# A change to a kernel

A Trainium2 kernel in raw Bass. Each change is traced through the code before it is run; then its result is given, and at the end why.

## The inputs

From the reference program:

~~~python
kernel_name = 'mk_conv_seq_d2_conv_nchw256_r4_32205c'
_drawn_inputs = setup_inputs
def setup_inputs(seed: int=0):
    np.random.seed(seed)
    _w = jnp.asarray
    def _rec_inputs():
        import jax
        import jax.numpy as jnp
        _gk = jax.random.key(seed)
        x = -0.000125 + 0.9999 * jax.random.normal(jax.random.fold_in(_gk, 1), (8, 64, 32, 32), jnp.float32)
        return x
    x = _rec_inputs()
    def _L0_conv_setup():
        import jax, jax.numpy as jnp
        import numpy as np
        HEADS = 8
        DIM_HEAD = 32
        EPS = 1e-05
        key = jax.random.key(seed)
        ks = jax.random.split(key, 4)
        dim = 64
        hidden = HEADS * DIM_HEAD
        x = jax.random.normal(ks[0], (8, dim, 32, 32), dtype=jnp.float32)
        g = jnp.ones((1, dim, 1, 1), jnp.float32)
        b = jnp.zeros((1, dim, 1, 1), jnp.float32)
        w_qkv = jax.random.normal(ks[1], (3 * hidden, dim), dtype=jnp.float32) * dim ** (-0.5)
        w_out = jax.random.normal(ks[2], (dim, hidden), dtype=jnp.float32) * hidden ** (-0.5)
        b_out = jnp.zeros((dim,), jnp.float32)
        return {'x': x, 'g': g, 'b': b, 'w_qkv': w_qkv, 'w_out': w_out, 'b_out': b_out}
    _L0_conv_all = _L0_conv_setup()
    _L0_conv_in = {k: v for k, v in _L0_conv_all.items() if k in ('g', 'b', 'w_qkv', 'w_out', 'b_out')}
    del _L0_conv_all
    def _L1_conv_setup():
        import jax, jax.numpy as jnp
        import numpy as np
        from jax import lax
        BN_EPS = 1e-05
        key = jax.random.key(seed)
        k1, k2 = jax.random.split(key)
        B, C, H, Wd = (32, 64, 56, 56)
        x = jax.random.normal(k1, (B, C, H, Wd), dtype=jnp.float32)
        W = jax.random.normal(k2, (C, C, 3, 3), dtype=jnp.float32) * 0.05
        gamma = jnp.ones((C,), dtype=jnp.float32)
        beta = jnp.zeros((C,), dtype=jnp.float32)
        return {'x': x, 'W': W, 'gamma': gamma, 'beta': beta}
    _L1_conv_all = _L1_conv_setup()
    _L1_conv_in = {k: v for k, v in _L1_conv_all.items() if k in ('W', 'gamma', 'beta')}
    del _L1_conv_all
    return {'x': x, 'L0_conv_g': _L0_conv_in['g'], 'L0_conv_b': _L0_conv_in['b'], 'L0_conv_w_qkv': _L0_conv_in['w_qkv'], 'L0_conv_w_out': _L0_conv_in['w_out'], 'L0_conv_b_out': _L0_conv_in['b_out'], 'L1_conv_W': _L1_conv_in['W'], 'L1_conv_gamma': _L1_conv_in['gamma'], 'L1_conv_beta': _L1_conv_in['beta']}
def setup_inputs(seed=0):
    import zlib
    import numpy as np
    out = dict(_drawn_inputs(seed))
    spreads = {'L0_conv_g': (1.0, 0.2),
     'L0_conv_b': (0.0, 0.1),
     'L0_conv_b_out': (0.0, 0.1),
     'L1_conv_gamma': (1.0, 0.2),
     'L1_conv_beta': (0.0, 0.1)}
    factors = {}
    for name, (base, spread) in spreads.items():
        noise = np.random.default_rng([zlib.crc32(name.encode()), seed]).standard_normal(out[name].shape)
        drawn = base * np.exp(spread * noise) if base else spread * noise
        out[name] = jnp.asarray(drawn.astype(out[name].dtype))
    for name, factor in factors.items():
        out[name] = (out[name] * factor).astype(out[name].dtype)
    return out
~~~

## The kernel

This version passes the check below.

~~~python
import concourse.bass as bass
from concourse import mybir
from contextlib import ExitStack
def attention_then_binary_conv(nc, x, ln_g, ln_b, w_qkv, w_out, b_out, conv_w, bn_gamma, bn_beta, out):
    f32, bf16, f16 = mybir.dt.float32, mybir.dt.bfloat16, mybir.dt.float16
    ALU, ACT, AX = mybir.AluOpType, mybir.ActivationFunctionType, mybir.AxisListType
    B, C, H, W = x.shape
    P = 128
    N = H * W
    HID = w_out.shape[1]
    DH = 32
    HEADS = HID // DH
    NT = HID // P
    HPT = P // DH
    PAIRS = B // 2
    BANK = 512
    HALVES = N // BANK
    UNITS = PAIRS * HALVES
    CH = N // P
    CPB = CH // HALVES
    TAPS = conv_w.shape[2] * conv_w.shape[3]
    ROWS = H // HALVES
    SCALE = float(DH) ** -0.5
    LN_EPS = BN_EPS = 1e-5
    LAST = B - 1
    OUT_PARTS = [(0, slice(0, N), False), (1, slice(0, BANK), False), (1, slice(BANK, N), True),
                 (2, slice(0, N), False), (3, slice(0, BANK), True), (3, slice(BANK, N), False)]
    AFFINE = [(0, slice(0, N)), (1, slice(0, N)), (2, slice(0, N)), (3, slice(0, BANK)), (3, slice(BANK, N))]
    AFFINE_OF = [1, 2, 2, 3, 4, 5]
    WARM = 7
    x_d = x.rearrange("(q b) c h w -> q (b c) (h w)", b=2)
    out_d = out.rearrange("(q b) c h w -> q (b c) (h w)", b=2)
    w_d = w_qkv.rearrange("(k t p) i -> k p t i", k=3, p=P)
    with ExitStack() as ctx:
        def sb(name, shape, dt=f32):
            return ctx.enter_context(nc.sbuf_tensor(name, shape, dt))
        def sem(name):
            return ctx.enter_context(nc.semaphore(name))
        ident = sb("ident", [P, P])
        ident_bf = sb("ident_bf", [P, P], bf16)
        mean_mat = sb("mean_mat", [P, P])
        center_mat = sb("center_mat", [P, P])
        fold = sb("fold", [P, 2, C])
        fold_neg = sb("fold_neg", [P, 2, C])
        unfold = sb("unfold", [P, P])
        eps = sb("eps", [P, 1])
        wk_in = sb("wk_in", [P, NT, 2, C])
        wq_in = sb("wq_in", [P, NT, 2, C])
        wv_in = sb("wv_in", [P, NT, 2, C])
        wo_in = sb("wo_in", [C, HID])
        wc_in = sb("wc_in", [C, C * TAPS])
        vec_rows = sb("vec_rows", [5, 2, C])
        vec = sb("vec", [P, 6])
        G_, B_, BO_, GA_, BE_, BS_ = range(6)
        wk_hi = sb("wk_hi", [P, NT, P], bf16)
        wk_lo = sb("wk_lo", [P, NT, P], bf16)
        wo_heads = sb("wo_heads", [P, NT, HPT, C])
        u_all = sb("u_all", [P, HEADS, C])
        wc_sign = sb("wc_sign", [C, TAPS, 2, C], bf16)
        wc_t = sb("wc_t", [P, 2, 6, C], bf16)
        X = sb("X", [P, PAIRS, N])
        XN = sb("XN", [P, PAIRS, N])
        sq = sb("sq", [P, 2, BANK])
        lnv = sb("lnv", [P, 2, BANK])
        rstd = sb("rstd", [P, 2, BANK])
        x_hi = sb("x_hi", [P, 2, N], bf16)
        x_lo = sb("x_lo", [P, 2, N], bf16)
        S = sb("S", [P, B, N], bf16)
        XT = sb("XT", [P, B, CH, 2, C], bf16)
        E = sb("E", [P, NT, N])
        et_hi = sb("et_hi", [P, NT, N], bf16)
        et_lo = sb("et_lo", [P, NT, N], bf16)
        negmax = sb("negmax", [P, NT])
        Z = sb("Z", [P, B, NT])
        rz = sb("rz", [P, NT])
        PT = sb("PT", [P, NT, P])
        R = sb("R", [P, NT, C])
        MM = sb("MM", [P, B, 2, C], bf16)
        SG = sb("SG", [P, B, H + 2, W + 2], bf16)
        Y = sb("Y", [P, N], f16)
        ST = sb("ST", [P, PAIRS, HALVES, 6])
        MV = sb("MV", [P, 2])
        FS = sb("FS", [P, 3])
        tiny = sb("tiny", [P, 6])
        ps = ctx.enter_context(nc.psum_tensor("ps", [P, 8, BANK], f32))
        def banks(a, n=2):
            return ps[:, a:a + n, :].rearrange("p a n -> p (a n)")
        pc = [ps[:, n, :] for n in range(4)]
        pv = [ps[:, 4, :], ps[:, 5, :]]
        xt_ps = [ps[:, 6, :].bitcast(bf16), ps[:, 7, :].bitcast(bf16)]
        k_ps = [banks(0), banks(2)]
        t_ps = [ps[:, 4, :], ps[:, 5, :]]
        d_ps = ps[:, 6, 0:NT * P]
        r_ps = ps[:, 7, 0:NT * C]
        m_ps = ps[:, 7, 256:256 + P]
        f_ps = [banks(0), banks(2)]
        c_ps = [banks(4), banks(6), banks(0), banks(2)]
        fs_ps = ps[:, 4, 0:3]
        two = range(2)
        x_loaded = [sem(f"x_loaded{n}") for n in range(PAIRS + 1)]
        wk_loaded, wo_loaded, wc_loaded = sem("wk_loaded"), sem("wo_loaded"), sem("wc_loaded")
        wv_loaded, wq_loaded = sem("wv_loaded"), sem("wq_loaded")
        vec_loaded, vec_ready = sem("vec_loaded"), sem("vec_ready")
        ident_zeroed, ident_ready, mats_ready = sem("ident_zeroed"), sem("ident_ready"), sem("mats_ready")
        heads_zeroed, wct_zeroed = sem("heads_zeroed"), sem("wct_zeroed")
        dve_const = sem("dve_const")
        wkt_done, wot_done, ct_done, u_done = sem("wkt_done"), sem("wot_done"), sem("ct_done"), sem("u_done")
        wkh_ready, wkl_ready, heads_ready, u_ready, wct_ready = (
            sem("wkh_ready"), sem("wkl_ready"), sem("heads_ready"), sem("u_ready"), sem("wct_ready"))
        wsign_ready = sem("wsign_ready")
        centered, squared, var_done, lnv_ready, rstd_ready = (
            sem("centered"), sem("squared"), sem("var_done"), sem("lnv_ready"), sem("rstd_ready"))
        scaled, hi_ready, lo_ready, xt_done = sem("scaled"), sem("hi_ready"), sem("lo_ready"), sem("xt_done")
        stacked = [sem(f"stacked{q}") for q in range(PAIRS)]
        xt_kept = [sem(f"xt_kept{s}") for s in two]
        k_ready = [sem(f"k_ready{t}") for t in two]
        max_ready = [sem(f"max_ready{t}") for t in two]
        exp_ready = [sem(f"exp_ready{t}") for t in two]
        et_done = [sem(f"et_done{h}") for h in two]
        eth_ready = [sem(f"eth_ready{h}") for h in two]
        etl_ready = [sem(f"etl_ready{h}") for h in two]
        d_done = [sem(f"d_done{t}") for t in two]
        pt_ready, r_done, rz_ready, r_ready, m_done, mm_ready = (
            sem("pt_ready"), sem("r_done"), sem("rz_ready"), sem("r_ready"), sem("m_done"), sem("mm_ready"))
        f_done = [sem(f"f_done{s}") for s in two]
        x1_ready = sem("x1_ready")
        sg_ready = sem("sg_ready")
        conv_done = sem("conv_done")
        y_ready = sem("y_ready")
        st_ready = sem("st_ready")
        mv_ready, fold_done, bn_step, bn_act, affine_ready = (
            sem("mv_ready"), sem("fold_done"), sem("bn_step"), sem("bn_act"), sem("affine_ready"))
        t_ready = sem("t_ready")
        o_dve, o_pool = sem("o_dve"), sem("o_pool")
        stored = sem("stored")
        sg_zeroed = sem("sg_zeroed")
        shifted = [sem(f"shifted{q}") for q in range(PAIRS)]
        block = ctx.enter_context(nc.Block())
        @block.sync
        def _(sp):
            for h in range(HALVES):
                sp.dma_start(X[:, 0, h * BANK:(h + 1) * BANK], x_d[0, :, h * BANK:(h + 1) * BANK]
                             ).then_inc(x_loaded[h], 16)
            for i, v in enumerate((ln_g.rearrange("a c h w -> a (c h w)"), ln_b.rearrange("a c h w -> a (c h w)"),
                                   b_out.unsqueeze(0), bn_gamma.unsqueeze(0), bn_beta.unsqueeze(0))):
                sp.dma_start(vec_rows[i:i + 1], v.unsqueeze(1).broadcast_to([1, 2, C])).then_inc(vec_loaded, 16)
            for q in range(1, PAIRS):
                sp.dma_start(X[:, q, :], x_d[q]).then_inc(x_loaded[q + 1], 16)
            for q in range(PAIRS):
                sp.wait_ge(hi_ready, 2 * q + 2)
                sp.dma_start(S[0:C, q * 2, :], x_hi[0:C, q % 2, :]).then_inc(stacked[q], 16)
                sp.dma_start(S[C:P, q * 2 + 1, :], x_hi[C:P, q % 2, :]).then_inc(stacked[q], 16)
                sp.wait_ge(lo_ready, 2 * q + 2)
                sp.dma_start(S[C:P, q * 2, :], x_lo[0:C, q % 2, :]).then_inc(stacked[q], 16)
                sp.dma_start(S[0:C, q * 2 + 1, :], x_lo[C:P, q % 2, :]).then_inc(stacked[q], 16)
            for q in range(PAIRS):
                sp.wait_ge(sg_ready, 2 * q + 2)
                sp.dma_start(SG[C:P, 2 * q, 0:H + 1, :], SG[0:C, 2 * q, 1:H + 2, :]).then_inc(shifted[q], 16)
                sp.dma_start(SG[0:C, 2 * q + 1, 0:H + 1, :], SG[C:P, 2 * q + 1, 1:H + 2, :]).then_inc(shifted[q], 16)
            for n, (q, part, by_pool) in enumerate(OUT_PARTS):
                sp.wait_ge(o_pool if by_pool else o_dve, sum(1 for m in OUT_PARTS[:n + 1] if m[2] == by_pool))
                sp.dma_start(out_d[q, :, part], XN[:, q, part]).then_inc(stored, 16)
            sp.wait_ge(stored, 16 * len(OUT_PARTS))
        @block.gpsimd
        def _(pool):
            nc.gpsimd.memset(ident[:], 0.0).then_inc(ident_zeroed, 1)
            pool.wait_ge(ident_zeroed, 1)
            nc.gpsimd.affine_select(out=ident[:], in_=ident[:], compare_op=ALU.not_equal, fill=1.0, base=0,
                                    pattern=[[-1, P]], channel_multiplier=1).then_inc(ident_ready, 1)
            for d in two:
                pool.dma_start(wk_in[:, :, d, :], w_d[1]).then_inc(wk_loaded, 16)
            pool.dma_start(wo_in[:], w_out).then_inc(wo_loaded, 16)
            pool.dma_start(wc_in[:], conv_w.rearrange("o i h w -> o (i h w)")).then_inc(wc_loaded, 16)
            for d in two:
                pool.dma_start(wv_in[:, :, d, :], w_d[2]).then_inc(wv_loaded, 16)
            for d in two:
                pool.dma_start(wq_in[:, :, d, :], w_d[0]).then_inc(wq_loaded, 16)
            nc.gpsimd.memset(SG[:, :, 0:H + 2:H + 1, :], 0.0).then_inc(sg_zeroed, 1)
            pool.wait_ge(sg_zeroed, 1)
            nc.gpsimd.memset(SG[:, :, :, 0:W + 2:W + 1], 0.0).then_inc(sg_zeroed, 1)
            for n, (q, part, by_pool) in enumerate(OUT_PARTS):
                if by_pool:
                    pool.wait_ge(t_ready, AFFINE_OF[n])
                    nc.gpsimd.tensor_tensor(XN[:, q, part], XN[:, q, part], X[:, q, part], ALU.add
                                            ).then_inc(o_pool, 1)
        @block.scalar
        def _(act):
            nc.scalar.preload_act_table_set("natural_log_exp_and_others")
            def square(n):
                act.wait_ge(centered, n + 1)
                if n >= 2:
                    act.wait_ge(var_done, n - 1)
                nc.scalar.activation(sq[:, n % 2, :], pc[n % 4], ACT.Square).then_inc(squared, 1)
            def inverse_std(n):
                act.wait_ge(var_done, n + 1)
                nc.scalar.activation(lnv[:, n % 2, :], pv[n % 2], ACT.Ln, bias=eps[:, 0:1]).then_inc(lnv_ready, 1)
                act.wait_ge(lnv_ready, n + 1)
                if n >= 2:
                    act.wait_ge(scaled, n - 1)
                nc.scalar.activation(rstd[:, n % 2, :], lnv[:, n % 2, :], ACT.Exp, scale=-0.5).then_inc(rstd_ready, 1)
            def keep_xt(n):
                q, h = n // HALVES, n % HALVES
                act.wait_ge(xt_done, n + 1)
                nc.scalar.copy(XT[:, 2 * q:2 * q + 2, h * CPB:(h + 1) * CPB].rearrange("p b k e c -> p (k e) b c"),
                               xt_ps[n % 2].rearrange("p (k b c) -> p k b c", b=2, c=C)).then_inc(xt_kept[n % 2], 1)
            act.wait_ge(dve_const, 1)
            square(0)
            square(1)
            inverse_std(0)
            act.wait_ge(wot_done, 1)
            act.wait_ge(heads_zeroed, 1)
            for g in range(HPT):
                rows = slice(g * DH, (g + 1) * DH)
                nc.scalar.copy(wo_heads[rows, :, g, :], ps[rows, 7, 0:NT * C].rearrange("p (t c) -> p t c", c=C)
                               ).then_inc(heads_ready, 1)
            for n in range(UNITS):
                if n > 0:
                    inverse_std(n)
                if n + 2 < UNITS:
                    square(n + 2)
                if n == 1:
                    act.wait_ge(wc_loaded, 16)
                    for d in two:
                        nc.scalar.activation(wc_sign[:, :, d, :].rearrange("o t i -> o i t"),
                                             wc_in[:].rearrange("o (i t) -> o i t", t=TAPS), ACT.Sign
                                             ).then_inc(wsign_ready, 1)
                    act.wait_ge(u_done, 1)
                    nc.scalar.activation(u_all[:].rearrange("p h c -> p (h c)"), ps[:, 7, :], ACT.Copy, scale=SCALE
                                         ).then_inc(u_ready, 1)
                if n >= 2 and n % 2 == 0:
                    keep_xt(n - 2)
            def exp(b, t):
                act.wait_ge(max_ready[t], b + 1)
                if not isinstance(b, int) or b:
                    act.wait_ge(et_done[1], b * 2 + t - 1)
                nc.scalar.activation(E[:, t, :], k_ps[t], ACT.Exp, bias=negmax[:, t:t + 1],
                                     accum_out=Z[:, bass.ds(b, 1), t]).then_inc(exp_ready[t], 1)
            def split_hi(b, t):
                for h in two:
                    act.wait_ge(et_done[h], b * 2 + t + 1)
                    act.wait_ge(d_done[t], b)
                    nc.scalar.copy(et_hi[:, t, h * BANK:(h + 1) * BANK], t_ps[h]).then_inc(eth_ready[h], 1)
            def keep_pt(b):
                act.wait_ge(d_done[1], b + 1)
                act.wait_ge(r_done, b)
                nc.scalar.copy(PT[:].rearrange("p t c -> p (t c)"), d_ps).then_inc(pt_ready, 1)
            def act_step(b):
                split_hi(b, 0)
                exp(b, 1)
                keep_pt(b - 1)
                split_hi(b, 1)
                exp(b + 1, 0)
            exp(0, 0)
            keep_xt(UNITS - 3)
            split_hi(0, 0)
            keep_xt(UNITS - 2)
            keep_xt(UNITS - 1)
            exp(0, 1)
            split_hi(0, 1)
            exp(1, 0)
            act_step(1)
            with act.Fori(2, LAST) as b:
                act_step(b)
            def signs(q):
                act.wait_ge(sg_zeroed, 2)
                act.wait_ge(x1_ready, q + 1)
                for d in two:
                    half = slice(d * C, d * C + C)
                    nc.scalar.activation(SG[half, 2 * q + d, 1:H + 1, 1:W + 1],
                                         X[half, q, :].rearrange("p (h w) -> p h w", h=H),
                                         ACT.Sign).then_inc(sg_ready, 1)
            def keep_y(h):
                act.wait_ge(conv_done, h + 1)
                nc.scalar.copy(Y[:, h * BANK:(h + 1) * BANK], c_ps[0][:, h * BANK:(h + 1) * BANK]).then_inc(y_ready, 1)
            split_hi(LAST, 0)
            exp(LAST, 1)
            keep_pt(LAST - 1)
            split_hi(LAST, 1)
            signs(0)
            keep_pt(LAST)
            signs(1)
            signs(2)
            keep_y(0)
            keep_y(1)
            signs(3)
            act.wait_ge(bn_step, 2)
            nc.scalar.activation(tiny[:, 1:2], tiny[:, 0:1], ACT.Ln, bias=eps[:, 0:1]).then_inc(bn_act, 1)
            act.wait_ge(bn_act, 1)
            nc.scalar.activation(tiny[:, 2:3], tiny[:, 1:2], ACT.Exp, scale=-0.5).then_inc(bn_act, 1)
            act.wait_ge(affine_ready, 1)
            for q, part in AFFINE:
                src = Y[:, part] if q == 0 else c_ps[q][:, part]
                nc.scalar.activation(XN[:, q, part], src, ACT.Identity, bias=tiny[:, 5:6], scale=tiny[:, 3:4]
                                     ).then_inc(t_ready, 1)
        @block.vector
        def _(dve):
            nc.vector.memset(mean_mat[:], 0.0).then_inc(mats_ready, 1)
            nc.vector.memset(eps[:], LN_EPS).then_inc(dve_const, 1)
            dve.wait_ge(mats_ready, 1)
            for d in two:
                nc.vector.memset(mean_mat[d * C:d * C + C, d * C:d * C + C], 1.0 / C).then_inc(mats_ready, 1)
            dve.wait_ge(ident_ready, 1)
            dve.wait_ge(mats_ready, 3)
            nc.vector.tensor_tensor(center_mat[:], ident[:], mean_mat[:], ALU.subtract).then_inc(mats_ready, 1)
            nc.vector.tensor_copy(ident_bf[:], ident[:]).then_inc(dve_const, 1)
            nc.vector.tensor_tensor(unfold[:, 0:C], ident[:, 0:C], ident[:, C:P], ALU.add).then_inc(dve_const, 1)
            dve.wait_ge(dve_const, 3)
            for d in two:
                nc.vector.tensor_scalar(fold[:, d, :], unfold[:, 0:C], 0.5, None, ALU.mult).then_inc(dve_const, 1)
                nc.vector.tensor_scalar(fold_neg[:, d, :], unfold[:, 0:C], -0.5, None, ALU.mult).then_inc(dve_const, 1)
            dve.wait_ge(dve_const, 7)
            nc.vector.tensor_tensor(unfold[:], ident[:], fold[:].rearrange("p d c -> p (d c)"),
                                    ALU.subtract).then_inc(dve_const, 1)
            nc.vector.memset(wo_heads[:], 0.0).then_inc(heads_zeroed, 1)
            nc.vector.memset(wc_t[:], 0.0).then_inc(wct_zeroed, 1)
            def normalise(n):
                q, h = n // HALVES, n % HALVES
                part = slice(h * BANK, (h + 1) * BANK)
                dve.wait_ge(rstd_ready, n + 1)
                nc.vector.scalar_tensor_tensor(XN[:, q, part], pc[n % 4], vec[:, G_:G_ + 1], rstd[:, n % 2, :],
                                               op0=ALU.mult, op1=ALU.mult).then_inc(scaled, 1)
                dve.wait_ge(scaled, n + 1)
                if n >= 4:
                    dve.wait_ge(xt_done, n - 3)
                    dve.wait_ge(stacked[q - 2], 64)
                nc.vector.tensor_scalar(x_hi[:, q % 2, part], XN[:, q, part], vec[:, B_:B_ + 1], None, ALU.add
                                        ).then_inc(hi_ready, 1)
                dve.wait_ge(hi_ready, n + 1)
                nc.vector.scalar_tensor_tensor(x_lo[:, q % 2, part], XN[:, q, part], vec[:, B_:B_ + 1],
                                               x_hi[:, q % 2, part], op0=ALU.add, op1=ALU.subtract
                                               ).then_inc(lo_ready, 1)
            def keep_xt(n):
                q, h = n // HALVES, n % HALVES
                dve.wait_ge(xt_done, n + 1)
                nc.vector.tensor_copy(XT[:, 2 * q:2 * q + 2, h * CPB:(h + 1) * CPB]
                                      .rearrange("p b k e c -> p (k e) b c"),
                                      xt_ps[n % 2].rearrange("p (k b c) -> p k b c", b=2, c=C)
                                      ).then_inc(xt_kept[1], 1)
            def row_max(b, t):
                dve.wait_ge(k_ready[t], b + 1)
                nc.vector.tensor_reduce(negmax[:, t:t + 1], k_ps[t], AX.X, ALU.max, negate=True
                                        ).then_inc(max_ready[t], 1)
            dve.wait_ge(wkt_done, 1)
            nc.vector.tensor_copy(vec[:, 0:5], ps[:, 6, NT * P:NT * P + 5]).then_inc(vec_ready, 1)
            nc.vector.tensor_copy(wk_hi[:].rearrange("p t c -> p (t c)"), ps[:, 6, 0:NT * P]).then_inc(wkh_ready, 1)
            dve.wait_ge(wkh_ready, 1)
            nc.vector.tensor_tensor(wk_lo[:].rearrange("p t c -> p (t c)"), ps[:, 6, 0:NT * P],
                                    wk_hi[:].rearrange("p t c -> p (t c)"), ALU.subtract).then_inc(wkl_ready, 1)
            dve.wait_ge(vec_ready, 1)
            nc.vector.tensor_tensor(vec[:, BS_:BS_ + 1], vec[:, B_:B_ + 1], vec[:, BO_:BO_ + 1], ALU.add
                                    ).then_inc(vec_ready, 1)
            for n in range(UNITS):
                normalise(n)
                if n == 1:
                    dve.wait_ge(ct_done, 1)
                    dve.wait_ge(wct_zeroed, 1)
                    taps = xt_ps[0][:, 0:TAPS * C].rearrange("p (r k c) -> p r k c", r=3, c=C)
                    for d in two:
                        own, ahead = slice(d * C, d * C + C), slice(C - d * C, P - d * C)
                        nc.vector.tensor_copy(wc_t[own, d, 0:3, :], taps[own, 0]).then_inc(wct_ready, 1)
                        nc.vector.tensor_copy(wc_t[ahead, d, 0:3, :], taps[ahead, 1]).then_inc(wct_ready, 1)
                        nc.vector.tensor_copy(wc_t[ahead, d, 3:6, :], taps[ahead, 2]).then_inc(wct_ready, 1)
                if n >= 3 and n % 2 and n < UNITS - 1:
                    keep_xt(n - 2)
                if n == UNITS - 3:
                    row_max(0, 0)
            def split_lo(b, t):
                for h in two:
                    dve.wait_ge(eth_ready[h], b * 2 + t + 1)
                    dve.wait_ge(d_done[t], b)
                    nc.vector.tensor_tensor(et_lo[:, t, h * BANK:(h + 1) * BANK], t_ps[h],
                                            et_hi[:, t, h * BANK:(h + 1) * BANK], ALU.subtract
                                            ).then_inc(etl_ready[h], 1)
            def divide_r(b):
                dve.wait_ge(exp_ready[1], b + 1)
                dve.wait_ge(exp_ready[0], b + 1)
                nc.vector.reciprocal(rz[:], Z[:, bass.ds(b, 1), :].rearrange("p b t -> p (b t)")).then_inc(rz_ready, 1)
                dve.wait_ge(rz_ready, b + 1)
                dve.wait_ge(r_done, b + 1)
                dve.wait_ge(m_done, b)
                for t in range(NT):
                    nc.vector.tensor_scalar(R[:, t, :], r_ps[:, t * C:(t + 1) * C], rz[:, t:t + 1], None,
                                            ALU.mult).then_inc(r_ready, 1)
            def split_m(b):
                dve.wait_ge(m_done, b + 1)
                hi, lo = (MM[:, bass.ds(b, 1), e, :].rearrange("p b c -> p (b c)") for e in two)
                nc.vector.tensor_scalar(hi, m_ps[:, 0:C], 1.0, None, ALU.mult).then_inc(mm_ready, 1)
                dve.wait_ge(mm_ready, b * 2 + 1)
                nc.vector.tensor_tensor(lo, m_ps[:, 0:C], hi, ALU.subtract).then_inc(mm_ready, 1)
            def dve_step(b, prev=True, pprev=True):
                row_max(b, 1)
                if pprev:
                    split_m(b - 2)
                split_lo(b, 0)
                row_max(b + 1, 0)
                split_lo(b, 1)
                if prev:
                    divide_r(b - 1)
            dve_step(0, prev=False, pprev=False)
            dve_step(1, pprev=False)
            with dve.Fori(2, LAST) as b:
                dve_step(b)
            def add_input(q):
                dve.wait_ge(f_done[q % 2], q // 2 + 1)
                nc.vector.scalar_tensor_tensor(X[:, q, :], f_ps[q % 2], vec[:, BS_:BS_ + 1], XN[:, q, :],
                                               op0=ALU.add, op1=ALU.add).then_inc(x1_ready, 1)
            def statistics(q, h):
                part = slice(h * BANK, (h + 1) * BANK)
                if q == 0:
                    dve.wait_ge(y_ready, h + 1)
                else:
                    dve.wait_ge(conv_done, HALVES * q + h + 1)
                nc.vector.bn_stats(ST[:, q, h, :], Y[:, part] if q == 0 else c_ps[q][:, part]).then_inc(st_ready, 1)
            row_max(LAST, 1)
            split_m(LAST - 2)
            split_lo(LAST, 0)
            add_input(0)
            split_lo(LAST, 1)
            divide_r(LAST - 1)
            add_input(1)
            add_input(2)
            split_m(LAST - 1)
            divide_r(LAST)
            split_m(LAST)
            add_input(3)
            for q in range(PAIRS):
                for h in range(HALVES):
                    statistics(q, h)
            dve.wait_ge(st_ready, PAIRS * HALVES)
            nc.vector.bn_aggr(MV[:], ST[:].rearrange("p q h e -> p (q h e)")).then_inc(mv_ready, 1)
            dve.wait_ge(fold_done, 1)
            nc.vector.tensor_copy(FS[:], fs_ps).then_inc(bn_step, 1)
            dve.wait_ge(bn_step, 1)
            nc.vector.scalar_tensor_tensor(tiny[:, 0:1], FS[:, 2:3], FS[:, 2:3], FS[:, 1:2], op0=ALU.mult,
                                           op1=ALU.add).then_inc(bn_step, 1)
            dve.wait_ge(bn_act, 2)
            nc.vector.tensor_tensor(tiny[:, 3:4], tiny[:, 2:3], vec[:, GA_:GA_ + 1], ALU.mult).then_inc(bn_step, 1)
            dve.wait_ge(bn_step, 3)
            nc.vector.scalar_tensor_tensor(tiny[:, 5:6], FS[:, 0:1], tiny[:, 3:4], vec[:, BE_:BE_ + 1], op0=ALU.mult,
                                           op1=ALU.add).then_inc(affine_ready, 1)
            for n, (q, part, by_pool) in enumerate(OUT_PARTS):
                if not by_pool:
                    dve.wait_ge(t_ready, AFFINE_OF[n])
                    nc.vector.tensor_tensor(XN[:, q, part], XN[:, q, part], X[:, q, part], ALU.add
                                            ).then_inc(o_dve, 1)
        @block.tensor
        def _(pe):
            def center(n):
                q, h = n // HALVES, n % HALVES
                pe.wait_ge(x_loaded[n if q == 0 else q + 1], 16)
                if n >= 4:
                    pe.wait_ge(scaled, n - 3)
                nc.tensor.matmul(pc[n % 4], center_mat[:], X[:, q, h * BANK:(h + 1) * BANK], start=True, stop=True
                                 ).then_inc(centered, 1)
            def variance(n):
                pe.wait_ge(squared, n + 1)
                if n >= 2:
                    pe.wait_ge(lnv_ready, n - 1)
                nc.tensor.matmul(pv[n % 2], mean_mat[:], sq[:, n % 2, :], start=True, stop=True
                                 ).then_inc(var_done, 1)
            def transpose_x(n):
                q, h = n // HALVES, n % HALVES
                pe.wait_ge(lo_ready, n + 1)
                if n >= 2:
                    pe.wait_ge(xt_kept[n % 2], n // 2)
                for k in range(CPB):
                    for e, src in enumerate((x_hi, x_lo)):
                        last = nc.tensor.transpose(xt_ps[n % 2][:, (2 * k + e) * P:(2 * k + e + 1) * P],
                                                   src[:, q % 2, (h * CPB + k) * P:(h * CPB + k + 1) * P],
                                                   ident_bf[:])
                last.then_inc(xt_done, 1)
            def keys(b, t):
                pe.wait_ge(exp_ready[t], b)
                for w, first in ((wk_hi, True), (wk_lo, False)):
                    for h in two:
                        last = nc.tensor.matmul(k_ps[t][:, h * BANK:(h + 1) * BANK], w[:, t, :],
                                                S[:, bass.ds(b, 1), h * BANK:(h + 1) * BANK]
                                                .rearrange("p b n -> p (b n)"), start=first, stop=not first)
                last.then_inc(k_ready[t], 1)
            pe.wait_ge(mats_ready, 3)
            for _ in range(WARM):
                nc.tensor.matmul(ps[:, 7, 0:P], mean_mat[:], mean_mat[:], start=True, stop=True)
            pe.wait_ge(mats_ready, 4)
            center(0)
            center(1)
            pe.wait_ge(wo_loaded, 16)
            for t in range(NT):
                last = nc.tensor.transpose(ps[:, 7, t * C:(t + 1) * C], wo_in[:, t * P:(t + 1) * P], ident[0:C, 0:C])
            last.then_inc(wot_done, 1)
            variance(0)
            pe.wait_ge(vec_loaded, 80)
            nc.tensor.transpose(ps[:, 6, NT * P:NT * P + 5], vec_rows[:].rearrange("v d c -> v (d c)"),
                                ident[0:5, 0:5])
            pe.wait_ge(wk_loaded, 32)
            for t in range(NT):
                last = nc.tensor.transpose(ps[:, 6, t * P:(t + 1) * P], wk_in[:, t].rearrange("p d i -> p (d i)"),
                                           ident[:])
            last.then_inc(wkt_done, 1)
            variance(1)
            center(2)
            for n in range(UNITS):
                if n > 1:
                    variance(n)
                if n + 3 < UNITS:
                    center(n + 3)
                if n == 0:
                    pe.wait_ge(wv_loaded, 32)
                    pe.wait_ge(heads_ready, HPT)
                    for t in range(NT):
                        last = nc.tensor.matmul(ps[:, 7, t * HPT * C:(t + 1) * HPT * C],
                                                wv_in[:, t].rearrange("p d i -> p (d i)"),
                                                wo_heads[:, t].rearrange("p h c -> p (h c)"), start=True, stop=True)
                    last.then_inc(u_done, 1)
                if n == 1:
                    pe.wait_ge(wsign_ready, 2)
                    pe.wait_ge(dve_const, 2)
                    pe.wait_ge(wkl_ready, 1)
                    for k in range(TAPS):
                        last = nc.tensor.transpose(xt_ps[0][:, k * C:(k + 1) * C],
                                                   wc_sign[:, k].rearrange("o d i -> o (d i)"), ident_bf[0:C, 0:C])
                    last.then_inc(ct_done, 1)
                if n == 2:
                    pe.wait_ge(wct_ready, 6)
                    pe.wait_ge(u_ready, 1)
                if n == UNITS - 1:
                    pe.wait_ge(wkl_ready, 1)
                    pe.wait_ge(stacked[0], 64)
                    pe.wait_ge(scaled, UNITS - 2)
                    keys(0, 0)
                if n >= 2:
                    transpose_x(n - 2)
            def transpose_e(b, t):
                pe.wait_ge(exp_ready[t], b + 1)
                for h in two:
                    pe.wait_ge(etl_ready[h], b * 2 + t)
                    for k in range(CPB):
                        last = nc.tensor.transpose(t_ps[h][:, k * P:(k + 1) * P],
                                                   E[:, t, (h * CPB + k) * P:(h * CPB + k + 1) * P], ident[:])
                    last.then_inc(et_done[h], 1)
            def context(b, t):
                if t == 0:
                    pe.wait_ge(pt_ready, b)
                for h in two:
                    pe.wait_ge(etl_ready[h], b * 2 + t + 1)
                    for k in range(h * CPB, (h + 1) * CPB):
                        for e in (et_hi, et_lo):
                            last = nc.tensor.matmul(d_ps[:, t * P:(t + 1) * P],
                                                    XT[:, bass.ds(b, 1), k].rearrange("p b d c -> p (b d c)"),
                                                    e[:, t, k * P:(k + 1) * P],
                                                    start=(k == 0 and e is et_hi), stop=(k == CH - 1 and e is et_lo))
                last.then_inc(d_done[t], 1)
            def project(b):
                pe.wait_ge(pt_ready, b + 1)
                pe.wait_ge(mm_ready, b * 2)
                for h in range(HEADS):
                    t, g = h // HPT, h % HPT
                    last = nc.tensor.matmul(r_ps[g * DH:(g + 1) * DH, t * C:(t + 1) * C],
                                            PT[:, t, g * DH:(g + 1) * DH], u_all[:, h, :], start=True, stop=True)
                last.then_inc(r_done, 1)
            def matrix(b):
                pe.wait_ge(r_ready, b * 2 + 2)
                for t in range(NT):
                    last = nc.tensor.matmul(m_ps, wq_in[:, t].rearrange("p d i -> p (d i)"),
                                            R[:, t:t + 1, :].broadcast_to([P, 2, C]), start=(t == 0),
                                            stop=(t == NT - 1))
                last.then_inc(m_done, 1)
            def pe_step(b, pprev=True):
                transpose_e(b, 0)
                if pprev:
                    matrix(b - 2)
                context(b - 1, 1)
                keys(b + 1, 0)
                transpose_e(b, 1)
                project(b - 1)
                context(b, 0)
                keys(b + 1, 1)
            pe.wait_ge(lnv_ready, UNITS)
            transpose_e(0, 0)
            transpose_x(UNITS - 2)
            pe.wait_ge(scaled, UNITS)
            keys(0, 1)
            transpose_x(UNITS - 1)
            keys(1, 0)
            transpose_e(0, 1)
            pe.wait_ge(xt_kept[0], UNITS // 2)
            context(0, 0)
            keys(1, 1)
            pe.wait_ge(wq_loaded, 32)
            pe.wait_ge(xt_kept[1], UNITS // 2)
            for q in range(1, PAIRS):
                pe.wait_ge(stacked[q], 64)
            pe_step(1, pprev=False)
            with pe.Fori(2, LAST) as b:
                pe_step(b)
            def apply_matrix(q):
                pe.wait_ge(mm_ready, 4 * q + 4)
                pe.wait_ge(x1_ready, max(q - 1, 0))
                for h in range(HALVES):
                    for e in two:
                        for d in two:
                            last = nc.tensor.matmul(f_ps[q % 2][d * C:d * C + C, h * BANK:(h + 1) * BANK],
                                                    MM[:, 2 * q + d, e, :],
                                                    S[:, 2 * q + d, h * BANK:(h + 1) * BANK],
                                                    start=(e == 0), stop=(e == 1))
                last.then_inc(f_done[q % 2], 1)
            def convolve(q, h):
                pe.wait_ge(shifted[q], 32)
                pe.wait_ge(sg_ready, 2 * q + 2)
                if q >= 2:
                    pe.wait_ge(x1_ready, q + 1)
                for k in range(6):
                    r, c = h * ROWS + k // 3, k % 3
                    for d in two:
                        last = nc.tensor.matmul(c_ps[q][d * C:d * C + C, h * BANK:(h + 1) * BANK],
                                                wc_t[:, d, k, :], SG[:, 2 * q + d, r:r + ROWS, c:c + W],
                                                start=(k == 0), stop=(k == 5))
                last.then_inc(conv_done, 1)
            transpose_e(LAST, 0)
            matrix(LAST - 2)
            apply_matrix(0)
            context(LAST - 1, 1)
            transpose_e(LAST, 1)
            apply_matrix(1)
            project(LAST - 1)
            context(LAST, 0)
            apply_matrix(2)
            context(LAST, 1)
            matrix(LAST - 1)
            for h in two:
                pe.wait_ge(etl_ready[h], B * NT)
            project(LAST)
            matrix(LAST)
            convolve(0, 0)
            apply_matrix(3)
            convolve(0, 1)
            pe.wait_ge(pt_ready, B)
            pe.wait_ge(mm_ready, 2 * B)
            for q in range(1, PAIRS):
                for h in range(HALVES):
                    convolve(q, h)
            pe.wait_ge(mv_ready, 1)
            pe.wait_ge(y_ready, HALVES)
            nc.tensor.matmul(fs_ps[:, 0:1], fold_neg[:].rearrange("p d c -> p (d c)"), MV[:, 0:1], start=True, stop=True)
            nc.tensor.matmul(fs_ps[:, 1:2], fold[:].rearrange("p d c -> p (d c)"), MV[:, 1:2], start=True, stop=True)
            nc.tensor.matmul(fs_ps[:, 2:3], unfold[:], MV[:, 0:1], start=True, stop=True).then_inc(fold_done, 1)
_INS = ["x", "L0_conv_g", "L0_conv_b", "L0_conv_w_qkv", "L0_conv_w_out", "L0_conv_b_out", "L1_conv_W",
        "L1_conv_gamma", "L1_conv_beta"]
def kernel(**inputs):
    import numpy as _np
    import concourse.bacc as _bacc
    from concourse import mybir as _mybir
    from concourse.bass_utils import run_bass_kernel_spmd as _run
    nc = _bacc.Bacc("TRN2", target_bir_lowering=False, num_devices=1)
    arrays, args = {}, []
    for name in _INS:
        a = _np.ascontiguousarray(inputs[name])
        arrays[f"in_{name}"] = a
        args.append(nc.dram_tensor(f"in_{name}", a.shape, _mybir.dt.from_np(a.dtype), kind="ExternalInput").ap())
    shape = _np.shape(inputs["x"])
    out = nc.dram_tensor("out_0", shape, _mybir.dt.float32, kind="ExternalOutput").ap()
    attention_then_binary_conv(nc, *args, out)
    r = _run(nc, [arrays], core_ids=[0])
    return r.results[0]["out_0"]
~~~

## The check

Each version is built for the chip and then run in the instruction-level simulator with its race detector on. The run must end, and the outputs must be finite and agree with the reference within bounds. A version can fail by a data race, a semaphore race, a deadlock, NaN or inf, wrong values, a read of memory that it has not written, or a refusal by the build. The simulator fills memory that was never written with NaN and refuses most reads of bytes that still belong to an earlier tile.

## Change 1, to the kernel above

~~~diff
--- before.py
+++ after.py
@@ -23,10 +23,9 @@
     SCALE = float(DH) ** -0.5
     LN_EPS = BN_EPS = 1e-5
     LAST = B - 1
-    OUT_PARTS = [(0, slice(0, N), False), (1, slice(0, BANK), False), (1, slice(BANK, N), True),
-                 (2, slice(0, N), False), (3, slice(0, BANK), True), (3, slice(BANK, N), False)]
-    AFFINE = [(0, slice(0, N)), (1, slice(0, N)), (2, slice(0, N)), (3, slice(0, BANK)), (3, slice(BANK, N))]
-    AFFINE_OF = [1, 2, 2, 3, 4, 5]
+    OUT_PARTS = [(0, slice(0, BANK), False), (0, slice(BANK, N), False), (1, slice(0, BANK), False), (1, slice(BANK, N), True), (2, slice(0, BANK), False), (2, slice(BANK, N), False), (3, slice(0, BANK), True), (3, slice(BANK, N), False)]
+    AFFINE = [(0, slice(0, BANK)), (0, slice(BANK, N)), (1, slice(0, BANK)), (1, slice(BANK, N)), (2, slice(0, BANK)), (2, slice(BANK, N)), (3, slice(0, BANK)), (3, slice(BANK, N))]
+    AFFINE_OF = [1, 2, 3, 4, 5, 6, 7, 8]
     WARM = 7
     x_d = x.rearrange("(q b) c h w -> q (b c) (h w)", b=2)
     out_d = out.rearrange("(q b) c h w -> q (b c) (h w)", b=2)
@@ -67,6 +66,7 @@
         x_lo = sb("x_lo", [P, 2, N], bf16)
         S = sb("S", [P, B, N], bf16)
         XT = sb("XT", [P, B, CH, 2, C], bf16)
+        XT_ring = sb("XT_ring", [P, 2, CH, 2, C], bf16)
         E = sb("E", [P, NT, N])
         et_hi = sb("et_hi", [P, NT, N], bf16)
         et_lo = sb("et_lo", [P, NT, N], bf16)
@@ -74,7 +74,7 @@
         Z = sb("Z", [P, B, NT])
         rz = sb("rz", [P, NT])
         PT = sb("PT", [P, NT, P])
-        R = sb("R", [P, NT, C])
+        R = sb("R", [P, NT, 2, C])
         MM = sb("MM", [P, B, 2, C], bf16)
         SG = sb("SG", [P, B, H + 2, W + 2], bf16)
         Y = sb("Y", [P, N], f16)
@@ -125,6 +125,7 @@
         f_done = [sem(f"f_done{s}") for s in two]
         x1_ready = sem("x1_ready")
         sg_ready = sem("sg_ready")
+        ring_ready = [sem(f"ring_ready{s}") for s in two]
         conv_done = sem("conv_done")
         y_ready = sem("y_ready")
         st_ready = sem("st_ready")
@@ -153,6 +154,12 @@
                 sp.wait_ge(lo_ready, 2 * q + 2)
                 sp.dma_start(S[C:P, q * 2, :], x_lo[0:C, q % 2, :]).then_inc(stacked[q], 16)
                 sp.dma_start(S[0:C, q * 2 + 1, :], x_lo[C:P, q % 2, :]).then_inc(stacked[q], 16)
+            for b in range(2, LAST - 1):
+                for s in two:
+                    sp.wait_ge(xt_kept[s], b // 2 + 1)
+                if b >= 4:
+                    sp.wait_ge(d_done[1], b - 1)
+                sp.dma_start(XT_ring[:, b % 2], XT[:, b]).then_inc(ring_ready[b % 2], 16)
             for q in range(PAIRS):
                 sp.wait_ge(sg_ready, 2 * q + 2)
                 sp.dma_start(SG[C:P, 2 * q, 0:H + 1, :], SG[0:C, 2 * q, 1:H + 2, :]).then_inc(shifted[q], 16)
@@ -244,12 +251,21 @@
                 act.wait_ge(d_done[1], b + 1)
                 act.wait_ge(r_done, b)
                 nc.scalar.copy(PT[:].rearrange("p t c -> p (t c)"), d_ps).then_inc(pt_ready, 1)
-            def act_step(b):
+            def scale_r(b, par):
+                act.wait_ge(rz_ready, b + 1)
+                act.wait_ge(r_done, b + 1)
+                if not isinstance(b, int) or b >= 2:
+                    act.wait_ge(m_done, b - par)
+                for t in range(NT):
+                    nc.scalar.activation(R[:, t, par, :], r_ps[:, t * C:(t + 1) * C], ACT.Copy, scale=rz[:, t:t + 1]
+                                         ).then_inc(r_ready, 1)
+            def act_step(b, par):
                 split_hi(b, 0)
                 exp(b, 1)
                 keep_pt(b - 1)
                 split_hi(b, 1)
                 exp(b + 1, 0)
+                scale_r(b - 1, 1 - par)
             exp(0, 0)
             keep_xt(UNITS - 3)
             split_hi(0, 0)
@@ -258,9 +274,11 @@
             exp(0, 1)
             split_hi(0, 1)
             exp(1, 0)
-            act_step(1)
-            with act.Fori(2, LAST) as b:
-                act_step(b)
+            act_step(1, 1)
+            with act.Fori(2, LAST - 1, 2) as b:
+                act_step(b, 0)
+                act_step(b + 1, 1)
+            act_step(LAST - 1, 0)
             def signs(q):
                 act.wait_ge(sg_zeroed, 2)
                 act.wait_ge(x1_ready, q + 1)
@@ -276,8 +294,10 @@
             exp(LAST, 1)
             keep_pt(LAST - 1)
             split_hi(LAST, 1)
+            scale_r(LAST - 1, 0)
             signs(0)
             keep_pt(LAST)
+            scale_r(LAST, 1)
             signs(1)
             signs(2)
             keep_y(0)
@@ -371,35 +391,34 @@
                     nc.vector.tensor_tensor(et_lo[:, t, h * BANK:(h + 1) * BANK], t_ps[h],
                                             et_hi[:, t, h * BANK:(h + 1) * BANK], ALU.subtract
                                             ).then_inc(etl_ready[h], 1)
-            def divide_r(b):
+            def reciprocal_z(b):
                 dve.wait_ge(exp_ready[1], b + 1)
                 dve.wait_ge(exp_ready[0], b + 1)
+                if not isinstance(b, int) or b:
+                    dve.wait_ge(r_ready, b * 2)
                 nc.vector.reciprocal(rz[:], Z[:, bass.ds(b, 1), :].rearrange("p b t -> p (b t)")).then_inc(rz_ready, 1)
-                dve.wait_ge(rz_ready, b + 1)
-                dve.wait_ge(r_done, b + 1)
-                dve.wait_ge(m_done, b)
-                for t in range(NT):
-                    nc.vector.tensor_scalar(R[:, t, :], r_ps[:, t * C:(t + 1) * C], rz[:, t:t + 1], None,
-                                            ALU.mult).then_inc(r_ready, 1)
             def split_m(b):
-                dve.wait_ge(m_done, b + 1)
-                hi, lo = (MM[:, bass.ds(b, 1), e, :].rearrange("p b c -> p (b c)") for e in two)
-                nc.vector.tensor_scalar(hi, m_ps[:, 0:C], 1.0, None, ALU.mult).then_inc(mm_ready, 1)
-                dve.wait_ge(mm_ready, b * 2 + 1)
-                nc.vector.tensor_tensor(lo, m_ps[:, 0:C], hi, ALU.subtract).then_inc(mm_ready, 1)
-            def dve_step(b, prev=True, pprev=True):
+                dve.wait_ge(m_done, b + 2)
+                hi, lo = (MM[:, bass.ds(b, 2), e, :] for e in two)
+                m = m_ps.rearrange("p (b c) -> p b c", c=C)
+                nc.vector.tensor_scalar(hi, m, 1.0, None, ALU.mult).then_inc(mm_ready, 2)
+                dve.wait_ge(mm_ready, b * 2 + 2)
+                nc.vector.tensor_tensor(lo, m, hi, ALU.subtract).then_inc(mm_ready, 2)
+            def dve_step(b, pair_ready, prev=True):
                 row_max(b, 1)
-                if pprev:
-                    split_m(b - 2)
+                if pair_ready:
+                    split_m(b - 3)
                 split_lo(b, 0)
                 row_max(b + 1, 0)
+                if prev:
+                    reciprocal_z(b - 1)
                 split_lo(b, 1)
-                if prev:
-                    divide_r(b - 1)
-            dve_step(0, prev=False, pprev=False)
-            dve_step(1, pprev=False)
-            with dve.Fori(2, LAST) as b:
-                dve_step(b)
+            dve_step(0, False, prev=False)
+            dve_step(1, False)
+            with dve.Fori(2, LAST - 1, 2) as b:
+                dve_step(b, False)
+                dve_step(b + 1, True)
+            dve_step(LAST - 1, False)
             def add_input(q):
                 dve.wait_ge(f_done[q % 2], q // 2 + 1)
                 nc.vector.scalar_tensor_tensor(X[:, q, :], f_ps[q % 2], vec[:, BS_:BS_ + 1], XN[:, q, :],
@@ -412,16 +431,15 @@
                     dve.wait_ge(conv_done, HALVES * q + h + 1)
                 nc.vector.bn_stats(ST[:, q, h, :], Y[:, part] if q == 0 else c_ps[q][:, part]).then_inc(st_ready, 1)
             row_max(LAST, 1)
-            split_m(LAST - 2)
+            split_m(LAST - 3)
+            reciprocal_z(LAST - 1)
             split_lo(LAST, 0)
             add_input(0)
             split_lo(LAST, 1)
-            divide_r(LAST - 1)
+            reciprocal_z(LAST)
             add_input(1)
             add_input(2)
             split_m(LAST - 1)
-            divide_r(LAST)
-            split_m(LAST)
             add_input(3)
             for q in range(PAIRS):
                 for h in range(HALVES):
@@ -537,42 +555,49 @@
                         last = nc.tensor.transpose(t_ps[h][:, k * P:(k + 1) * P],
                                                    E[:, t, (h * CPB + k) * P:(h * CPB + k + 1) * P], ident[:])
                     last.then_inc(et_done[h], 1)
-            def context(b, t):
+            def context(b, t, par=0):
                 if t == 0:
                     pe.wait_ge(pt_ready, b)
+                xt = XT[:, b] if isinstance(b, int) else XT_ring[:, par]
                 for h in two:
                     pe.wait_ge(etl_ready[h], b * 2 + t + 1)
                     for k in range(h * CPB, (h + 1) * CPB):
-                        for e in (et_hi, et_lo):
-                            last = nc.tensor.matmul(d_ps[:, t * P:(t + 1) * P],
-                                                    XT[:, bass.ds(b, 1), k].rearrange("p b d c -> p (b d c)"),
-                                                    e[:, t, k * P:(k + 1) * P],
-                                                    start=(k == 0 and e is et_hi), stop=(k == CH - 1 and e is et_lo))
+                        nc.tensor.matmul(d_ps[:, t * P:(t + 1) * P], xt[:, k].rearrange("p d c -> p (d c)"),
+                                         et_hi[:, t, k * P:(k + 1) * P], start=(k == 0), stop=False)
+                    for k in range(h * CPB, (h + 1) * CPB):
+                        d = k % 2
+                        last = nc.tensor.matmul(d_ps[d * C:d * C + C, t * P:(t + 1) * P], xt[:, k, 0, :],
+                                                et_lo[:, t, k * P:(k + 1) * P], start=False, stop=(k >= CH - 2))
                 last.then_inc(d_done[t], 1)
-            def project(b):
+            def project(b, par):
                 pe.wait_ge(pt_ready, b + 1)
-                pe.wait_ge(mm_ready, b * 2)
+                if not isinstance(b, int) or b:
+                    pe.wait_ge(r_ready, b * 2)
+                if not isinstance(b, int) or b >= 2:
+                    pe.wait_ge(mm_ready, (b - par) * 2)
                 for h in range(HEADS):
                     t, g = h // HPT, h % HPT
                     last = nc.tensor.matmul(r_ps[g * DH:(g + 1) * DH, t * C:(t + 1) * C],
                                             PT[:, t, g * DH:(g + 1) * DH], u_all[:, h, :], start=True, stop=True)
                 last.then_inc(r_done, 1)
             def matrix(b):
-                pe.wait_ge(r_ready, b * 2 + 2)
+                pe.wait_ge(r_ready, b * 2 + 4)
                 for t in range(NT):
                     last = nc.tensor.matmul(m_ps, wq_in[:, t].rearrange("p d i -> p (d i)"),
-                                            R[:, t:t + 1, :].broadcast_to([P, 2, C]), start=(t == 0),
+                                            R[:, t].rearrange("p b c -> p (b c)"), start=(t == 0),
                                             stop=(t == NT - 1))
-                last.then_inc(m_done, 1)
-            def pe_step(b, pprev=True):
+                last.then_inc(m_done, 2)
+            def pe_step(b, par, pair_ready):
                 transpose_e(b, 0)
-                if pprev:
-                    matrix(b - 2)
-                context(b - 1, 1)
+                if pair_ready:
+                    matrix(b - 3)
+                context(b - 1, 1, 1 - par)
                 keys(b + 1, 0)
                 transpose_e(b, 1)
-                project(b - 1)
-                context(b, 0)
+                project(b - 1, 1 - par)
+                if not isinstance(b, int):
+                    pe.wait_ge(ring_ready[par], (b - par) * 8)
+                context(b, 0, par)
                 keys(b + 1, 1)
             pe.wait_ge(lnv_ready, UNITS)
             transpose_e(0, 0)
@@ -589,9 +614,11 @@
             pe.wait_ge(xt_kept[1], UNITS // 2)
             for q in range(1, PAIRS):
                 pe.wait_ge(stacked[q], 64)
-            pe_step(1, pprev=False)
-            with pe.Fori(2, LAST) as b:
-                pe_step(b)
+            pe_step(1, 1, False)
+            with pe.Fori(2, LAST - 1, 2) as b:
+                pe_step(b, 0, False)
+                pe_step(b + 1, 1, True)
+            pe_step(LAST - 1, 0, False)
             def apply_matrix(q):
                 pe.wait_ge(mm_ready, 4 * q + 4)
                 pe.wait_ge(x1_ready, max(q - 1, 0))
@@ -616,20 +643,19 @@
                                                 start=(k == 0), stop=(k == 5))
                 last.then_inc(conv_done, 1)
             transpose_e(LAST, 0)
-            matrix(LAST - 2)
+            matrix(LAST - 3)
             apply_matrix(0)
             context(LAST - 1, 1)
             transpose_e(LAST, 1)
             apply_matrix(1)
-            project(LAST - 1)
+            project(LAST - 1, 0)
             context(LAST, 0)
             apply_matrix(2)
             context(LAST, 1)
-            matrix(LAST - 1)
             for h in two:
                 pe.wait_ge(etl_ready[h], B * NT)
-            project(LAST)
-            matrix(LAST)
+            project(LAST, 1)
+            matrix(LAST - 1)
             convolve(0, 0)
             apply_matrix(3)
             convolve(0, 1)
~~~

### Trace

1. The diff hunk by hunk.
 - `OUT_PARTS`, `AFFINE`, `AFFINE_OF`: eight half-width pieces; they touch `t_ready`, `o_dve`, `o_pool`.
 - `XT_ring` [P,2,8,2,64] bf16 is new, 4096 bytes. `R` gains a parity dim and grows by 512 bytes. `ring_ready[0..1]` are new.
 - SP gains ring copies for b = 2..5, with waits on `xt_kept` and `d_done[1]`.
 - ACT gains `scale_r`, and its Fori now steps by 2.
 - DVE: `divide_r` becomes `reciprocal_z`, `split_m` handles two batches, and the Fori steps by 2.
 - PE: `context` picks `XT` or `XT_ring` and shortens the low-half matmuls. `project` and `pe_step` take parities, `matrix` handles two batches, and the tail changes.

2. Constants: B=8, LAST=7, C=64, NT=2, CH=8, CPB=4, UNITS=8, BANK=512. The large tensors (X, XN, S, XT, SG) take about 84 KB and the rest roughly 65 KB, so 4.5 KB more is far from the limit.

3. Output pieces. ACT increments `t_ready` once per AFFINE entry, in the same order as OUT_PARTS, and `AFFINE_OF` is 1..8. Pool waits for 4 and 7, DVE for the others. SP counts `sum(...)` per adding engine and ends at 16·8 = 128. Each add finds its own half finished.

4. R parity and `matrix`. `scale_r(b, par)` writes `R[:, t, par, :]`. `matrix(b)` waits for `r_ready` ≥ 2b+4, so both batches' four increments are in. For b=0 that is 4, from `scale_r(0,0)` in `act_step(1)` and `scale_r(1,1)` in `act_step(2)`. Its moving operand is [P,128], its output `m_ps` is [P,128], and `m_done` rises by 2. Does `scale_r(2,0)` overwrite R too early? It waits for `m_done` ≥ 2, which `matrix(0)` gives. For b=6 it waits for 6, which `matrix(4)` gives.

5. `split_m(b)`. It waits for `m_done` ≥ b+2; its hi write takes `mm_ready` from 2b to 2b+2, and its lo write waits for that and ends at 2b+4. `apply_matrix(q)` needs 4q+4, which split_m(2q) reaches exactly.

6. Bank 7 holds `r_ps` and `m_ps`. Could ACT's `scale_r` read meet DVE's `split_m` read? `project(2,0)` waits for `mm_ready` ≥ 4, the end of split_m(0), and `scale_r(2)` waits for `r_done` ≥ 3. `matrix(0)` writes only after `r_ready` ≥ 4, and `project(1,1)` waits for `r_ready` ≥ 2. The users of the bank alternate under semaphores.

7. `rz`. `reciprocal_z(b)` waits for `r_ready` ≥ 2b, so scale_r(b-1) has read the old values; scale_r(b) waits for `rz_ready` ≥ b+1. For a cycle: DVE step b needs scale_r(b-2), which ACT issues at the end of step b-1 and which needs project(b-2) in PE step b-1. That project's needs (keep_pt(b-2) and the earlier split) lie before it on the other queues. No cycle appears. At the tail, `project(LAST-1, 0)` needs `r_ready` 12 and `mm_ready` 12, from scale_r(5) in `act_step(6)` and from split_m(4), both ahead. `project(7,1)` needs `r_ready` 14, from scale_r(6), which ACT reaches before signs(0).

8. Loop ranges. `Fori(2, LAST - 1, 2)` gives b=2 and b=4, so bodies 2,3,4,5, followed by a Python step 6. PE, ACT and DVE agree. `matrix` runs for 0, 2, 4, 6: two in the loop, one in the tail, one last.

9. Low-half matmuls in `context`. The hi pass with `start=(k == 0)` covers all 128 rows. The lo pass adds x_hi times et_lo into rows 0:64 for even k and 64:128 for odd k. The rows of `PT` are later contracted against a `u_all` whose two halves are equal, because `wv_in` is loaded twice, so where the terms land does not matter. The dropped x_lo·et_lo product is second order. The bits set by the first pass make `start=False` accumulate, per the Trainium skill's PSUM page.

10. Ring filling. SP copies XT[:,2] to slot 0, XT[:,3] to slot 1, XT[:,4] to slot 0 after `d_done[1]` ≥ 3, and XT[:,5] to slot 1 after `d_done[1]` ≥ 4. Units for b=2 are 2 and 3; the waits `xt_kept[s]` ≥ 2 cover them. Slot reuse: batch 4 replaces batch 2 only after context(2,1), which closes that overwrite.

11. Ring reading. `xt = XT[:, b] if isinstance(b, int) else XT_ring[:, par]`. Python step 1 runs `context(0,1)` and `context(1,0)` on XT itself. In the first Fori trip, `pe_step(b, 0, False)` with b=2 issues `context(b - 1, 1, 1 - par)`. The argument `b - 1` is an expression on the loop value, not an int, so the operand is `XT_ring[:, 1]`, although the batch is 1. Does anything put batch 1 in slot 1? SP's loop is `range(2, LAST - 1)`, so slot 1's first writer is b=3, and batch 1 never enters the ring.

12. Is that read ordered against the b=3 DMA? The ring wait, `pe.wait_ge(ring_ready[par], (b - par) * 8)`, comes after `context(b - 1, ...)`, and in this half step it names `ring_ready[0]` ≥ 16. `ring_ready[1]` is first waited on in `pe_step(b + 1, 1, True)`. No other semaphore that PE waits on before this read carries the completion of that DMA. In the other direction, SP issues it after `xt_kept` ≥ 2 with no `d_done` wait (b<4), so the read is not ordered before the write either. The DMA write of `XT_ring[:, 1]` and PE's weight read in `context(1,1)` therefore conflict with no order. Per the Trainium skill's DMA page, only the full semaphore count shows that data has landed.

13. Consequence by timing. SP reaches the b=3 copy soon after the last stacking DMAs, well before PE's step 2, so the bytes are probably batch 3's. Batch 1's second t half would then be computed from the wrong image. If they had not landed, the bytes would be unwritten. The second trip is sound: at b=4, `context(3,1)` reads slot 1, which holds batch 3, already waited for by step 3, and the b=5 overwrite waits for `d_done[1]` ≥ 4.

14. After the loop, `pe_step(LAST - 1, 0, False)` has int arguments, so context(5,1) and context(6,0) read XT directly. The boundary fault exists only on entry.

15. Weighing. The unordered pair on slot 1 stands on every schedule and is met during the run, ahead of any comparison. Wrong values for batch 1 follow from the same read and rank second; an unwritten read is possible only if the DMA is late. The forecast is a data race on `XT_ring[:, 1]` between SP's b=3 copy and PE's `context(1,1)`.

Verdict before the run: it fails with a data race (chance of passing: 3 in 100).

### Result

The version failed with a data race.

~~~text
RaceCondition: Single-core race (core 0)
READ(XT_ring) without proper synchronization with prior op WRITE(XT_ring) that updates ring_ready1 to 16, but this READ only waited on ring_ready1 >= 0. The prior op is SDMA packets on HWDGE queue of SP (qSPDynamicHW) engines 0,1,2,3,4,5,6,7,8,9,10,11,12,13,14,15 (#27 on engine 0).
Prior Instruction I-91 :  SP DMACopy wait:S[xt_kept1]>=2 out=[dt.bfloat16@XT_ring_set+1024:[[2048, 128], [1, 1024]]] in=[dt.bfloat16@XT_set+3072:[[8192, 128], [1, 1024]]] queue=qSPDynamicHW mode=Copy oob_is_err=True cce_op=AluOpType.bypass single_packet=False ant_dge_precooked=False  update:S[ring_ready1]+=16
Current Instruction I-1137 :  PE Matmult wait:S[etl_ready0]>=R[PE_tmp_1134] out=[dt.float32@ps_set+3200:[[4096, 128], [1, 128]]] in=[dt.bfloat16@et_hi_set+1024:[[2048, 128], [1, 128]], dt.bfloat16@XT_ring_set+1024:[[2048, 128], [1, 128]]] start_tensor_calc=True stop_tensor_calc=False tile_size=(128, 128) tile_position=(0, 0) 
~~~

## Trying a fix

Steps 11 and 12 found it: I-91 copies `XT_set+3072`, batch 3, into slot 1 and raises `ring_ready1` to 16; I-1137 is `context(1, 1)` reading that slot, having waited for 0. Batch 1 must enter the ring first, be waited for, and outlive its reader.

~~~diff
--- before.py
+++ after.py
@@ -155,8 +155,8 @@
                 sp.dma_start(S[C:P, q * 2, :], x_lo[0:C, q % 2, :]).then_inc(stacked[q], 16)
                 sp.dma_start(S[0:C, q * 2 + 1, :], x_lo[C:P, q % 2, :]).then_inc(stacked[q], 16)
-            for b in range(2, LAST - 1):
+            for b in range(1, LAST - 1):
                 for s in two:
                     sp.wait_ge(xt_kept[s], b // 2 + 1)
-                if b >= 4:
+                if b >= 3:
                     sp.wait_ge(d_done[1], b - 1)
                 sp.dma_start(XT_ring[:, b % 2], XT[:, b]).then_inc(ring_ready[b % 2], 16)
@@ -597,5 +597,5 @@
                 project(b - 1, 1 - par)
                 if not isinstance(b, int):
-                    pe.wait_ge(ring_ready[par], (b - par) * 8)
+                    pe.wait_ge(ring_ready[par], (b + par) * 8)
                 context(b, 0, par)
                 keys(b + 1, 1)
@@ -616,4 +616,5 @@
                 pe.wait_ge(stacked[q], 64)
             pe_step(1, 1, False)
+            pe.wait_ge(ring_ready[1], 16)
             with pe.Fori(2, LAST - 1, 2) as b:
                 pe_step(b, 0, False)
~~~

Batch 1 now fills slot 1 and PE waits for 16 before the loop. Batch 3 overwrites only after `d_done[1]` reaches 2. Slot 1 counts become 16, 32, 48, matching `(b + par) * 8`; slot 0 keeps 16, 32. The added waits name earlier work, so no cycle appears. The remaining risk is a hidden fault in the other hunks or an error bound missed through the dropped low product. Chance of passing: 87 in 100.

The patched version passed the check.

The run confirms that the patched version builds, ends, has no race and agrees with the reference; it was not run on a chip. No run tested the patch's four edits, in three hunks, apart. The patch cures the fault. It adds one ring copy, and batch 3's copy now waits for batch 1's last read. "Batch 1 must enter the ring first" is too strong: steps 2 and 3 peeled off as Python steps would read `XT` directly, given a wait for batch 3's copy before a loop from 4.

## Why change 1 failed

The message names the unordered pair. The deciding rule is that a PE read and an SP copy's write of the same bytes need an order: the read waits for the write, or the write waits for the read. Here neither did, and a wait for batch 3's copy alone would have given the read the wrong batch. The Trainium skill's DMA page agrees that only the full count shows landed data. Before the change each batch had its own part of `XT`, written once, and PE waited on both `xt_kept` semaphores before the loop, so a read that lagged by one batch needed nothing more.

A chip would be harmed: by the code, slot 1 never holds batch 1, whatever the timing (not run).

The trace in hindsight. The forecast was right, and steps 11 and 12 decided it. The result settles part of step 13's doubt: the checker recorded the batch 3 write as the prior op, so the unwritten case was not what this run reported. Step 13's wrong values for batch 1 were the second fault named; no run shows them, and by the code the patched version does not have them. The cleared steps on `R`, `rz`, bank 7 and the shortened `context` fit the pass of the patched version, which leaves those lines unchanged.

To carry over. When a loop body with a lagging access such as `b - 1` moves to a ring, check for the first trip that the batch peeled off before the loop was put in its slot, that a wait covers that copy, and that the slot's next copy waits for the read.
